# A change to a kernel

A Trainium2 kernel in raw Bass for eight cores. Each change is traced through the code before it is run; then its result is given, and at the end why.

## The inputs

From the reference program:

~~~python
kernel_name = 'mk_sandwich_d1_jaxref_2048_5f0d7f'
def setup_inputs(seed: int = 0):
    np.random.seed(seed)
    _w = jnp.asarray
    def _L0_attn_setup():
        import jax, jax.numpy as jnp
        import numpy as np
        import math
        D = 256
        N = 2048
        B = 8
        N_PLUS_1 = 2048
        key = jax.random.key(seed)
        k1, k2, k3, k4, k5 = jax.random.split(key, 5)
        scale = 1.0 / math.sqrt(D)
        return {'Z_in': jax.random.normal(k1, (B, D + 1, N), dtype=jnp.float32), 'A_l': jax.random.normal(k2, (D, D), dtype=jnp.float32) * scale, 'r_l': jax.random.normal(k3, (1,), dtype=jnp.float32), 'B_l': jax.random.normal(k4, (D, D), dtype=jnp.float32) * scale, 'C_l': jax.random.normal(k5, (D, D), dtype=jnp.float32) * scale}
    _L0_attn_in = _L0_attn_setup()
    def _L0_ffn_setup():
        import jax, jax.numpy as jnp
        import numpy as np
        HIDDEN = 2048
        INTER = 5632
        B, S = (2, 2048)
        def _ternary(key, shape):
            return jax.random.randint(key, shape, -1, 2).astype(jnp.float32)
        key = jax.random.key(seed)
        ks = jax.random.split(key, 7)
        x = jax.random.normal(ks[0], (B, S, HIDDEN), dtype=jnp.float32)
        gate_w = _ternary(ks[1], (INTER, HIDDEN))
        up_w = _ternary(ks[2], (INTER, HIDDEN))
        down_w = _ternary(ks[3], (HIDDEN, INTER))
        gate_s = jax.random.uniform(ks[4], (INTER,), minval=0.01, maxval=0.1, dtype=jnp.float32)
        up_s = jax.random.uniform(ks[5], (INTER,), minval=0.01, maxval=0.1, dtype=jnp.float32)
        down_s = jax.random.uniform(ks[6], (HIDDEN,), minval=0.01, maxval=0.1, dtype=jnp.float32)
        return {'x': x, 'gate_w': gate_w, 'up_w': up_w, 'down_w': down_w, 'gate_s': gate_s, 'up_s': up_s, 'down_s': down_s}
    _L0_ffn_in = _L0_ffn_setup()
    _d = {
        "L0_attn_Z_in": _L0_attn_in["Z_in"],
        "L0_attn_A_l": _L0_attn_in["A_l"],
        "L0_attn_r_l": _L0_attn_in["r_l"],
        "L0_attn_B_l": _L0_attn_in["B_l"],
        "L0_attn_C_l": _L0_attn_in["C_l"],
        "L0_ffn_gate_w": _L0_ffn_in["gate_w"],
        "L0_ffn_up_w": _L0_ffn_in["up_w"],
        "L0_ffn_down_w": _L0_ffn_in["down_w"],
        "L0_ffn_gate_s": _L0_ffn_in["gate_s"],
        "L0_ffn_up_s": _L0_ffn_in["up_s"],
        "L0_ffn_down_s": _L0_ffn_in["down_s"],
    }
    _x0 = _d["L0_attn_Z_in"]
    _d["L0_attn_Z_in"] = jax.random.normal(jax.random.fold_in(jax.random.key(seed), 1), (4, 2048, 2048), dtype=_x0.dtype)
    del _x0
    return _d
~~~

## The kernel

This version passes the check below. Parts that the changes do not touch are left out, as marked.

~~~python
from contextlib import ExitStack
import numpy as np
import ml_dtypes
import concourse.bass as bass
import concourse.mybir as mybir
from concourse.bass_utils import run_bass_kernel_spmd
F32 = mybir.dt.float32
BF16 = mybir.dt.bfloat16
AF = mybir.ActivationFunctionType
ALU = mybir.AluOpType
AX = mybir.AxisListType
P = 128
D = 2048
R = 1024
DT = R // P
NT = D // P
MQ = 512
NQ = D // MQ
J = 256
II = 5632
IT = II // P
HT = D // P
EPS = 1e-5
ORD = [2, 3, 0, 1, 4, 5, 6, 7]
BLKS = [4] * 9 + [8]
BASE = [sum(BLKS[:b]) for b in range(len(BLKS))]
NB = len(BLKS)
WS = 3
HS = 8
DS = 6
NM = IT
A11, A12, A21, A22, S1, S2, S4 = range(7)
S3 = A21
B11, B21, B12, B22, T1, T2, T4 = range(7)
T3 = B12
PROD = {1: (A11, B11), 2: (A12, B21), 3: (S4, B22), 4: (A22, T4),
        5: (S1, T1), 6: (S2, T2), 7: (S3, T3)}
C_RL, C_MK, C_OM, C_LM, C_GS, C_US = 0, 1, 9, 17, 18, 62
C_N = 106
ENGS = ("sync", "gpsimd", "scalar", "vector", "tensor")
OWN = {"scalar": "AC", "vector": "DV", "tensor": "PE"}
class Prog:
    def __init__(self, nc, es):
        self.nc, self.es = nc, es
        self.sems, self.count = {}, {}
        self.lists = {e: [] for e in ENGS}
    def bump(self, name, n):
        if name not in self.sems:
            self.sems[name] = self.es.enter_context(self.nc.semaphore(name))
            self.count[name] = 0
        self.count[name] += n
        return (name, self.count[name])
    def put(self, eng, fn, after=(), sem=None, n=1):
        tok = self.bump(sem, n) if sem else None
        self.lists[eng].append((tuple(after), fn, sem, n))
        return tok
    def pe(self, fn, after=(), sig=True):
        return self.put("tensor", fn, after, "PE" if sig else None)
    def dv(self, fn, after=()):
        return self.put("vector", fn, after, "DV")
    def ac(self, fn, after=()):
        return self.put("scalar", fn, after, "AC")
    def dma(self, eng, sem, out, in_, after=()):
        return self.put(eng, lambda e: e.dma_start(out, in_), after, sem, 16)
    def emit(self):
        with self.nc.Block() as blk:
            for ename in ENGS:
                def body(eng, ename=ename):
                    seen = {}
                    for after, fn, sem, n in self.lists[ename]:
                        for tok in after:
                            if tok is None:
                                continue
                            s, v = tok
                            if v > seen.get(s, 0):
                                eng.wait_ge(self.sems[s], v)
                                seen[s] = v
                        if fn is None:
                            continue
                        ins = fn(eng)
                        if sem is not None:
                            ins.then_inc(self.sems[sem], n)
                blk_fn = {"sync": blk.sync, "gpsimd": blk.gpsimd,
                          "scalar": blk.scalar, "vector": blk.vector,
                          "tensor": blk.tensor}[ename]
                blk_fn(body)
def build_nc():
    nc = bass.Bass("TRN2", target_bir_lowering=False,
                   dynamic_dma_scratch_size=4096)
    t_x = nc.dram_tensor("x", [R, D], F32, kind="ExternalInput")
    t_xtop = nc.dram_tensor("xtop", [J, D], F32, kind="ExternalInput")
    t_bc = nc.dram_tensor("bc", [P, 3, 2, J], F32, kind="ExternalInput")
    t_cpk = nc.dram_tensor("cpk", [P, C_N], F32, kind="ExternalInput")
    t_idm = nc.dram_tensor("idm", [P, 2, P], BF16, kind="ExternalInput")
    t_gu = nc.dram_tensor("gu", [NM, P, 4, R], F32, kind="ExternalInput")
    t_dw = nc.dram_tensor("dw", [II, D], F32, kind="ExternalInput")
    t_ds = nc.dram_tensor("dsr", [P, D], F32, kind="ExternalInput")
    t_y = nc.dram_tensor("y", [R, D], F32, kind="ExternalOutput")
    es = ExitStack()
    pg = Prog(nc, es)
    glob = ExitStack()
    def sb(name, shape, dtype=F32, stack=glob):
        return stack.enter_context(nc.sbuf_tensor(name, shape, dtype))
# ... lines 104 to 136 left out
    lnW = sb("lnW", [P, DT])
    rW = sb("rW", [P, DT])
    bW = sb("bW", [P, DT])
    nmW = sb("nmW", [P, DT])
    wpart = sb("wpart", [P, DT, NQ])
    qpart = sb("qpart", [P, DT, NQ])
    mqW = sb("mqW", [P, DT])
    qlast = sb("qlast", [P, 1])
    def views(size, *groups):
        out = []
        for group in groups:
            with ExitStack() as s:
                out.append([sb(n, sh, dt, s) for n, sh, dt in group])
        sb(f"hold{nc.sbuf_base}", [P, size // 4])
        return out
    ((vp, lc, pc), (stg,), (hdn, tmp, sg)) = views(
        28672,
        [("vp", [P, 2, D], F32), ("lc", [P, 2, D], BF16),
         ("pc", [P, D], BF16)],
        [("stg", [P, 3, 2, J], F32)],
        [("hdn", [P, HS, R], BF16), ("tmp", [P, 4, MQ], F32),
         ("sg", [P, 4, MQ], BF16)])
    ((att,), (acc,)) = views(
        65536, [("att", [P, NT, D], BF16)], [("acc", [P, DT, D], F32)])
    ((bop,), (_, bcb, amixb, gT, Xn, V), (x1r, junk)) = views(
        57344,
        [("bop", [P, 7, 8, MQ], BF16)],
        [("padA", [P, 32768 // 4], F32),
         ("bcb", [P, 2, 2, J], BF16), ("amixb", [P, 2, J], BF16),
         ("gT", [P, 2, J], BF16),
         ("Xn", [P, 2, D], BF16), ("V", [P, 2, D], BF16)],
        [("x1r", [P, 4, D], F32), ("junk", [P, D], BF16)])
    ((_, xT, xr), (wr, dwb), (dwx1, _, dsB, dwx0)) = views(
        67584,
        [("padB", [P, 22528 // 4], F32), ("xT", [P, 3, NT, P], BF16),
         ("xr", [P, 4, D], F32)],
        [("wr", [P, WS, 7, R], BF16), ("dwb", [P, DS, D], BF16)],
        [("dwx1", [P, D], BF16), ("padC", [P, 24576 // 4], F32),
         ("dsB", [P, D], F32), ("dwx0", [P, D], BF16)])
    psum = ExitStack()
    ps = psum.enter_context(nc.psum_tensor("ps", [P, 8, MQ], F32))
    def bank16(b):
        return ps[:, b, :].bitcast(BF16)
    T0B, TRB, LNB = (0, 1, 2, 3), (4, 5), (6, 7)
    tok_bank = {b: () for b in range(8)}
    XCUT = [(0, R), (R, D)]
    xtop_ld = {}
    for k, (lo, hi) in enumerate(XCUT):
        for jt in range(2):
            xtop_ld[(jt, k)] = pg.dma(
                "sync", f"xt{jt}{k}", xr[:, 2 + jt, lo:hi],
                t_xtop.ap()[jt * P:(jt + 1) * P, lo:hi])
    bc_t = pg.dma("gpsimd", "bc", bcb[:, :, :, :], t_bc.ap()[:, 0:2],
                  [xtop_ld[(0, 0)]])
    x_ld, spill, lnf_done, x1_tok = {}, {}, {}, {}
    xslot = [i % 4 for i in range(DT)]
    def load_x(i, after=()):
        dt = ORD[i]
        x_ld[i] = pg.dma("sync", f"xl{xslot[i]}", xr[:, xslot[i], :],
                         t_x.ap()[dt * P:(dt + 1) * P, :], after)
    load_x(0, [xtop_ld[(0, 1)]])
    idm_ld = pg.dma("sync", "idm", idm[:, :, :], t_idm.ap())
    cpk_ld = pg.dma("sync", "cpk", cpk[:, :], t_cpk.ap())
    load_x(1)
    amx_ld = pg.dma("sync", "amx", stg[:, 2, :, :], t_bc.ap()[:, 2])
    eps_t = pg.dv(lambda e: e.memset(eps_c[:, :], EPS))
    pg.ac(lambda e: e.activation(warm[:, :], eps_c[:, :], AF.Ln,
                                 bias=eps_c[:, :]), [eps_t])
    idle_t = pg.dv(lambda e: e.memset(att[:, NT - 1, 0:MQ], 0.0))
    def idle(n, after):
        for k in range(n):
            pg.pe(lambda e: e.matmul(
                ps[:, 3, :], att[:, NT - 1, 0:P], att[:, NT - 1, 0:MQ],
                start=True, stop=True), after if k == 0 else (), sig=False)
    idle(17, [idle_t, xtop_ld[(0, 0)]])
    g_t = []
    for kt in range(2):
        for it in range(2):
# ... lines 215 to 218 left out
        g_t.append(pg.ac(lambda e, kt=kt: e.copy(
            gT[:, kt, :], ps[:, LNB[kt], 0:J]), [t]))
        tok_bank[LNB[kt]] = (g_t[-1],)
    idle(8, [])
    for k, (lo, hi) in enumerate(XCUT):
        for jt in range(2):
            for c in range(lo // MQ, hi // MQ):
                t = pg.dv(lambda e, jt=jt, c=c: e.bn_stats(
                    bnx[:, jt, c, :], xr[:, 2 + jt, c * MQ:(c + 1) * MQ]),
                    [xtop_ld[(jt, k)]])
    for jt in range(2):
# ... lines 230 to 237 left out
    nb = pg.dv(lambda e: e.scalar_tensor_tensor(
        nbx[:, :], mvx[:, 1, 0:1], -1.0, rx[:, 1:2], ALU.mult, ALU.mult),
        [mvx_t, t])
    xn_t = {}
    for q in range(NQ):
        qs = slice(q * MQ, (q + 1) * MQ)
        xn_t[(0, q)] = pg.dv(lambda e, qs=qs: e.tensor_scalar(
            Xn[:, 0, qs], xr[:, 2, qs], mvx[:, 0, 0:1], rx[:, 0:1],
            ALU.subtract, ALU.mult), [t])
        xn_t[(1, q)] = pg.ac(lambda e, qs=qs: e.activation(
            Xn[:, 1, qs], xr[:, 3, qs], AF.Identity, scale=rx[:, 1:2],
            bias=nbx[:, :]), [nb])
    load_x(2, [xn_t[(0, 3)]])
# ... lines 251 to 253 left out
    def stats_chunk(i, c):
        sl = xslot[i]
        st_tok[i] = pg.dv(lambda e: e.bn_stats(
            bn6[:, c, :], xr[:, sl, c * MQ:(c + 1) * MQ]),
            [x_ld[i], st_tok.get(i - 1)])
    def stats_end(i):
        dt = ORD[i]
        t = pg.dv(lambda e: e.bn_aggr(
            mv1[:, dt, :], bn6[:, :, :].rearrange("p a b -> p (a b)")),
            [st_tok[i]])
        st_tok[i] = t
        nm_tok[i] = pg.dv(lambda e: e.tensor_scalar_mul(
            nmu1[:, dt:dt + 1], mv1[:, dt, 0:1], -1.0), [t])
        e1_tok[i] = pg.dv(lambda e: e.tensor_scalar(
            e1[:, dt:dt + 1], mv1[:, dt, 1:2], EPS, EPS, ALU.add, ALU.mult),
            [t])
    def prep_scale(i):
        dt = ORD[i]
        rl = cpk[:, C_RL:C_RL + 1]
        if dt < 2:
# ... lines 274 to 278 left out
            d = pg.dv(lambda e: e.tensor_tensor(
                sS[:, dt:dt + 1], sd1[:, dt:dt + 1],
                cpk[:, C_OM + dt:C_OM + dt + 1], ALU.mult), [a, cpk_ld])
            s_tok[i] = pg.dv(lambda e: e.scalar_tensor_tensor(
                sS[:, dt:dt + 1], cpk[:, C_MK + dt:C_MK + dt + 1], rl,
# ... lines 284 to 288 left out
    def prep_cast(i, half):
        dt, sl = ORD[i], xslot[i]
        hs = slice(half * R, (half + 1) * R)
        cast_tok[(i, half)] = pg.ac(lambda e: e.activation(
            pc[:, hs], xr[:, sl, hs], AF.Identity, bias=nmu1[:, dt:dt + 1]),
            [nm_tok[i], *pc_free])
    def evict(eng, out, in_, after):
        if eng == "scalar":
            return pg.ac(lambda e: e.copy(out, in_), after)
        return pg.dv(lambda e: e.tensor_copy(out, in_), after)
# ... lines 299 to 368 left out
        src = ps[:, bk - 1:bk + 1, :]
# ... lines 370 to 394 left out
    def epi(i, q):
        dt, bk, sl = ORD[i], t0_bank[(i, q)], xslot[i]
        qs = slice(q * MQ, (q + 1) * MQ)
        v_epi[(i, q)] = pg.dv(lambda e: e.scalar_tensor_tensor(
            vp[:, i % 2, qs], ps[:, bk, :], sS[:, dt:dt + 1], xr[:, sl, qs],
            ALU.mult, ALU.add, accum_out=nacc[:, dt, q:q + 1]),
            [t0_tok[(i, q)], s_tok[i], x1_tok.get(i - 2), *amx_t])
        tok_bank[bk] = (v_epi[(i, q)],)
    sq1_t, va_t, ra_t, sqb_t, ltr_t, lnfT_t = {}, {}, {}, {}, {}, {}
    bop_t = {}
    def square1(i, half):
        dt = ORD[i]
        hs = slice(half * R, (half + 1) * R)
        sq1_t[i] = pg.ac(lambda e: e.activation(
            lc[:, i % 2, hs], vp[:, i % 2, hs], AF.Square,
            accum_out=sq1[:, dt, half:half + 1]),
            [v_epi[(i, 2 * half + 1)], ltr_t.get(i - 2), sq1_t.get(i)])
    def norm_a_sum(i):
        dt = ORD[i]
        c = slice(dt, dt + 1)
        a = pg.dv(lambda e: e.reduce_sum(m1s[:, c], nacc[:, dt, :], AX.X),
                  [v_epi[(i, 3)]])
        va_t[i] = pg.dv(lambda e: e.scalar_tensor_tensor(
            va[:, c], m1s[:, c], -1.0 / (D * D), m1s[:, c],
            ALU.mult, ALU.mult), [a])
    def norm_a_var(i):
        dt = ORD[i]
        c = slice(dt, dt + 1)
        b = pg.dv(lambda e: e.reduce_sum(q1s[:, c], sq1[:, dt, :], AX.X),
                  [sq1_t[i]])
        ra_t[i] = pg.dv(lambda e: e.scalar_tensor_tensor(
            va[:, c], q1s[:, c], 1.0 / D, va[:, c], ALU.mult, ALU.add),
            [va_t[i], b])
    def norm_a_dv(i):
        norm_a_sum(i)
        norm_a_var(i)
    def norm_a_ac(i):
        dt = ORD[i]
        c = slice(dt, dt + 1)
        a = pg.ac(lambda e: e.activation(
            lnA[:, c], va[:, c], AF.Ln, bias=e1[:, c]), [ra_t[i], e1_tok[i]])
        ra_t[i] = pg.ac(lambda e: e.activation(
            rN[:, c], lnA[:, c], AF.Exp, scale=-0.5), [a])
    cn_t = {}
    def x1(i):
        dt, sl = ORD[i], xslot[i]
        c = slice(dt, dt + 1)
        x1_tok[i] = pg.dv(lambda e: e.scalar_tensor_tensor(
            xr[:, sl, :], vp[:, i % 2, :], rN[:, c], xr[:, sl, :],
            ALU.mult, ALU.add, accum_out=s2a[:, c]),
            [ra_t[i], sq1_t[i]])
        spill[i] = pg.dma("sync", f"sp{i}",
                          t_y.ap()[dt * P:(dt + 1) * P, :], xr[:, sl, :],
                          [x1_tok[i]])
    def square2(i):
        dt, sl = ORD[i], xslot[i]
        sqb_t[i] = pg.ac(lambda e: e.activation(
            lc[:, i % 2, :], xr[:, sl, :], AF.Square,
            accum_out=q2a[:, dt:dt + 1]), [x1_tok[i], sq1_t[i]])
    def norm_b_dv(i):
        dt = ORD[i]
        c = slice(dt, dt + 1)
        a = pg.dv(lambda e: e.scalar_tensor_tensor(
            vb[:, c], s2a[:, c], -1.0 / (D * D), s2a[:, c],
            ALU.mult, ALU.mult), [x1_tok[i]])
        cn_t[i] = pg.dv(lambda e: e.scalar_tensor_tensor(
            cN[:, c], m1s[:, c], -1.0 / D, rN[:, c], ALU.mult, ALU.mult),
            [ra_t[i]])
        sqb_t[i] = pg.dv(lambda e: e.scalar_tensor_tensor(
            vb[:, c], q2a[:, c], 1.0 / D, vb[:, c], ALU.mult, ALU.add),
            [a, sqb_t[i]])
    def norm_b_ac(i):
        dt, sl = ORD[i], xslot[i]
        c = slice(dt, dt + 1)
        a = pg.ac(lambda e: e.activation(
            lnB[:, c], vb[:, c], AF.Ln, bias=eps_c[:, :]), [sqb_t[i]])
        a = pg.ac(lambda e: e.activation(
            r2[:, c], lnB[:, c], AF.Exp, scale=-0.5), [a])
        b = pg.dv(lambda e: e.scalar_tensor_tensor(
            ng2[:, c], s2a[:, c], -1.0 / D, r2[:, c], ALU.mult, ALU.mult),
            [a])
        lnf_done[i] = pg.ac(lambda e: e.activation(
            lc[:, i % 2, :], xr[:, sl, :], AF.Identity, scale=r2[:, c],
            bias=ng2[:, c]), [b])
    def ltr(i):
# ... lines 480 to 491 left out
                       bop[:, (B11, B21, B12, B22)[g + 2 * (dt // 4)], :,
                           o:o + P],
                       bank16(bk).rearrange("p (k c) -> p k c", c=P), [t])
            tok_bank[bk] = (ev,)
            lnfT_t.setdefault(dt // 4, {})[g] = ev
        ltr_t[i] = t
        if dt >= 4 and i < DT - 2:
            t_sums(i)
    def t_sums(i):
        dt = ORD[i]
        o = (dt % 4) * P
        for out, in0, in1 in ((T1, B12, B11), (T2, B22, T1), (T4, B21, T2)):
            bop_t[out] = pg.dv(lambda e, out=out, in0=in0, in1=in1:
                               e.tensor_tensor(
                bop[:, out, :, o:o + P], bop[:, in0, :, o:o + P],
                bop[:, in1, :, o:o + P], ALU.subtract),
                [*lnfT_t[0].values(), *lnfT_t[1].values(),
                 bop_t.get(in1)])
    w_ld, dw_ld, w_free = {}, {}, {}
    def load_w(m, after=()):
        s = m % WS
        w_ld[m] = pg.dma("gpsimd", f"w{s}", wr[:, s, 0:4, :],
                         t_gu.ap()[m], after)
    def dw_at(gi):
        return {IT - 2: dwx0, IT - 1: dwx1}.get(gi, dwb[:, gi % DS, :])
    def load_dw(gi, after=()):
        dw_ld[gi] = pg.dma("gpsimd", f"d{gi % DS}", dw_at(gi)[:, :],
                           t_dw.ap()[gi * P:(gi + 1) * P, :], after)
    def t0_pe(i, q):
        for nt in range(NT):
            t0_mm(i, q, nt)
    def t0(i, q):
        t0_pe(i, q)
        epi(i, q)
    def chunks(i):
        return [lambda c=c: stats_chunk(i, c) for c in range(4)]
    def ends(i):
        stats_end(i)
        prep_scale(i)
    def amix_cast():
        amx_t.append(pg.ac(lambda e: e.copy(
            amixb[:, :, :], stg[:, 2, :, :]), [amx_ld]))
    def phase(q, side, ts):
        done = {t: 0 for t in ts}
        for nt in range(NT):
            score_mm(q, nt)
            for t in ts:
                i, tq, lo = t
                if nt >= lo:
                    upto = -(-(nt + 1 - lo) * NT // (NT - lo))
                    for k in range(done[t], upto):
                        t0_mm(i, tq, k)
                    done[t] = upto
            if nt % 2 == 1:
                for f in side.get(nt // 2, ()):
                    f()
    v_mm(0, (0, 1))
# ... lines 549 to 585 left out
    for i in range(2, DT):
# ... lines 587 to 607 left out
        t0_pe(i, 2)
        if i + 1 < DT:
            prep_tr(i + 1, (0,))
            for nt in range(4):
                t0_mm(i, 3, nt)
            prep_tr(i + 1, (1,))
        norm_b_dv(p)
        norm_b_ac(p)
        if i + 3 < DT:
            load_x(i + 3, [spill[p], lnf_done[p]])
        square1(i, 0)
        epi(i, 2)
        for nt in range(4 if i + 1 < DT else 0, NT):
            t0_mm(i, 3, nt)
        epi(i, 3)
        square1(i, 1)
    sl_t, hd_t, hd_gi, hd_last = {}, {}, {}, {}
    sg_free = {q: tuple(pc_free) for q in range(4)}
    acc_t = {}
    def silu(gi, q, src, after):
        sl_t[q] = pg.ac(lambda e: e.activation(
            sg[:, q, :], src, AF.Silu, scale=cpk[:, C_GS + gi:C_GS + gi + 1]),
            [*after, *sg_free[q]])
        return sl_t[q]
    def gated(gi, h, q, src, after):
        if gi < HS:
            free = x1_tok[6 + gi // 4]
        else:
            free = hd_last[gi - HS]
        t = pg.dv(lambda e: e.scalar_tensor_tensor(
            hdn[:, gi % HS, h * MQ:(h + 1) * MQ], src,
            cpk[:, C_US + gi:C_US + gi + 1], sg[:, q, :],
            ALU.mult, ALU.mult), [*after, sl_t[q], free])
        sg_free[q] = (t,)
        hd_gi[(gi, h)] = t
        return t
    def plain_pe(m, gi, h, bk):
        for ht in range(HT):
            t = pg.pe(lambda e, ht=ht: e.matmul(
                ps[:, bk, :],
                wr[:, m, gi * 2 + ht // 8, (ht % 8) * P:(ht % 8 + 1) * P],
                bop[:, (B11, B21, B12, B22)[2 * h + ht // 8], ht % 8, :],
                start=(ht == 0), stop=(ht == HT - 1)),
                [w_ld[m], *lnfT_t[h].values(), *tok_bank[bk]]
                if ht == 0 else (), sig=(ht == HT - 1))
        w_free[m] = t
        return t
    def plain_post(m, gi, h, bk, t):
        f = gated if m else silu_of
        tok_bank[bk] = (f(gi, h, 2 + gi, ps[:, bk, :], [t]),)
    def silu_of(gi, h, q, src, after):
        return silu(gi, q, src, after)
    RING, CB = (4, 6, 7), 5
    cmb, st, tmp_free, tmp_n = {}, {}, {}, [0]
    def combos(m):
        u = wr[:, m % WS, :, :]
        def one(out, in0, in1, op, *needs):
            def f():
                cmb[(m, out)] = pg.dv(lambda e: e.tensor_tensor(
                    u[:, out, :], u[:, in0, :], u[:, in1, :], op),
                    [w_ld[m], *(cmb[(m, n)] for n in needs)])
            return f
        return [one(S1, A21, A22, ALU.add),
                one(S2, S1, A11, ALU.subtract, S1),
                one(S4, A12, S2, ALU.subtract, S2),
                one(S3, A11, A21, ALU.subtract)]
    def copied(m, name, bk, t):
        k = tmp_n[0] % 4
        tmp_n[0] += 1
        c = pg.ac(lambda e: e.copy(tmp[:, k, :], ps[:, bk, :]),
                  [t, *tmp_free[k]])
        st[(m, name)] = (k, c)
        tok_bank[bk] = (c,)
    def joined_up(m, name, bk, t, li, h):
        k, c = st[(m, name)]
        a = pg.dv(lambda e: e.tensor_tensor(
            tmp[:, k, :], tmp[:, k, :], ps[:, bk, :], ALU.add), [t, c])
        tok_bank[bk] = (a,)
        tmp_free[k] = (used(m, li, h, tmp[:, k, :], a),)
    def used(m, li, h, src, after):
        gi, q = 2 * (m // 2) + li, 2 * li + h
        if m % 2 == 0:
            return silu(gi, q, src, [after])
        return gated(gi, h, q, src, [after])
    def product(m, k):
        a_bk = RING[2 * (m - 2) % 3]
        b_bk = RING[(2 * (m - 2) + 1) % 3]
        bk = {2: CB, 5: b_bk, 3: b_bk}.get(k, a_bk)
        ws, bs = PROD[k]
        need = [w_ld[m], *tok_bank[bk], cmb.get((m, ws)), bop_t.get(bs),
                *(lnfT_t[bs // 2].values() if bs < T1 and k != 7 else ())]
        for c in range(8):
            t = pg.pe(lambda e, c=c: e.matmul(
                ps[:, bk, :], wr[:, m % WS, ws, c * P:(c + 1) * P],
                bop[:, bs, c, :], start=(k in (1, 2, 5) and c == 0),
                stop=(c == 7), skip_group_check=(k not in (1, 2))),
                need if c == 0 else (), sig=(c == 7))
        if k == 1:
            copied(m, "P1", bk, t)
        elif k == 2:
            joined_up(m, "P1", bk, t, 0, 0)
        elif k == 6:
            copied(m, "U2", bk, t)
        elif k == 5:
            st[(m, "P5")] = t
            tok_bank[bk] = (t,)
        elif k == 7:
            copied(m, "U3", bk, t)
            joined_up(m, "U3", b_bk, st[(m, "P5")], 1, 1)
        elif k == 4:
            tok_bank[bk] = (used(m, 1, 0, ps[:, bk, :], t),)
        else:
            joined_up(m, "U2", bk, t, 0, 1)
            w_free[m] = t
    part_t = {}
    def acc_part(tt, ks, banks, name):
        src = ps[:, banks[0]:banks[-1] + 1, :].rearrange("p a b -> p (a b)")
        acc_t[(tt, name)] = pg.dv(lambda e: e.tensor_tensor(
            acc[:, tt, ks], acc[:, tt, ks], src, ALU.add),
            [part_t[banks[-1] % 4], acc_t[tt]])
        for bk in banks:
            tok_bank[bk] = (acc_t[(tt, name)],)
    def down_mm(b, tt, banks, order, sig):
        for k, (li, hc) in enumerate(order):
            gi = BASE[b] + li
            w = [hd_gi[(gi, tt // 4)], dw_ld[gi]]
            if li == 0:
                w += tok_bank[banks[hc]]
            t = pg.pe(lambda e, gi=gi, li=li, hc=hc: e.matmul(
                ps[:, banks[hc], :],
                hdn[:, gi % HS, tt * P:(tt + 1) * P],
                dw_at(gi)[:, hc * MQ:(hc + 1) * MQ],
                start=(li == 0), stop=(li == BLKS[b] - 1)), w,
                sig=(k == len(order) - 1 or sig(li, hc)))
            part_t[hc] = t
        return t
    def acc_add(b, tt, banks, t):
        src = ps[:, banks[0]:banks[0] + 4, :]
        dst = acc[:, tt, :].rearrange("p (a b) -> p a b", b=MQ)
        if b == 0:
            acc_t[tt] = pg.dv(lambda e: e.tensor_copy(dst, src), [t])
        else:
            acc_t[tt] = pg.dv(lambda e: e.tensor_tensor(
                dst, dst, src, ALU.add), [t, acc_t[tt]])
        for bk in banks:
            tok_bank[bk] = (acc_t[tt],)
    def never(li, hc):
        return False
    def down(b, tt):
        nb = BLKS[b]
        t = down_mm(b, tt, (0, 1, 2, 3),
                    [(li, hc) for li in range(nb) for hc in range(4)], never)
        if tt == DT - 1:
            for li in range(nb):
                hd_last[BASE[b] + li] = t
        acc_add(b, tt, (0, 1, 2, 3), t)
    last = DT - 1
# ... lines 765 to 779 left out
    ltr(last)
    t_sums(last)
    tmp_free[0] = tmp_free[1] = (ltr_t[6],)
    tmp_free[2] = tmp_free[3] = (ltr_t[7],)
    product(2, 1)
    product(2, 2)
    for gi in range(4):
        i = 5 + gi // 2
        load_dw(gi, [spill[i], lnf_done[i]])
    for n, (m, gi) in enumerate(((0, 0), (0, 1), (1, 0), (1, 1))):
        t = plain_pe(m, gi, 1, n)
        plain_post(m, gi, 1, n, t)
        if n == 1:
            load_w(3, [w_free[0]])
            for f in combos(2):
                f()
    bop_t[T3] = pg.dv(lambda e: e.tensor_tensor(
        bop[:, T3, :, :], bop[:, B22, :, :], bop[:, B12, :, :], ALU.subtract),
        [w_free[1], *lnfT_t[1].values()])
    load_w(4, [w_free[1]])
    for m in range(2, NM):
        b = next(k for k in range(NB) if 2 * (m // 2) < BASE[k] + BLKS[k])
        n = m - BASE[b]
        cs = combos(m + 1) if m + 1 < NM else [lambda: None] * 4
        n_d = (0, 3, 3, 2)[n] if 0 < b and n < 4 else 0
        done = (0, 0, 3, 6, 8)[min(n, 4)]
        product(m, 6)
        cs[0]()
        product(m, 5)
        cs[1]()
        if n_d:
            down(b - 1, done)
        product(m, 7)
        cs[2]()
        if m + 1 < NM:
            product(m + 1, 1)
            if n_d == 3:
                down(b - 1, done + 1)
            product(m, 4)
            cs[3]()
            product(m + 1, 2)
            if n_d:
                down(b - 1, done + n_d - 1)
            product(m, 3)
            if m + 3 < NM:
                load_w(m + 3, [w_free[m]])
            if m == 2:
                for gi in range(4, DS):
                    load_dw(gi, [spill[7], lnf_done[7]])
        if b > 0 and n == 3:
            for li in range(BLKS[b - 1]):
                gi = BASE[b - 1] + li + DS
                if gi < BASE[-1] + 2:
                    load_dw(gi, [hd_last[gi - DS]])
        if m == NM - 4:
            for gi in range(BASE[-1] + 2, IT - 2):
                load_dw(gi, [hd_last[gi - DS]])
        if m == NM - 3:
            load_dw(IT - 2, [w_free[NM - 3]])
            ds_ld = pg.dma("sync", "dsb", dsB[:, :], t_ds.ap(),
                           [w_free[NM - 3]])
        if m == NM - 2:
            load_dw(IT - 1, [w_free[NM - 2]])
    b = NB - 1
    inv = {dt: i for i, dt in enumerate(ORD)}
    t = down_mm(b, 0, (0, 1, 2, 3),
                [(li, hc) for li in range(6) for hc in range(4)], never)
    product(NM - 1, 4)
    product(NM - 1, 3)
    t = down_mm(b, 0, (0, 1, 2, 3),
                [(li, hc) for li in (6, 7) for hc in range(4)], never)
    acc_add(b, 0, (0, 1, 2, 3), t)
    x1_at = {0: 0, 2: 1, 6: 2, 7: 3}
    x1_ld = {}
    for tt, s in x1_at.items():
        lo = 3 * MQ if tt == 6 else 0
        x1_ld[tt] = pg.dma("sync", f"xo{tt}", x1r[:, s, lo:],
                           t_y.ap()[tt * P:(tt + 1) * P, lo:],
                           [spill[inv[tt]], w_free[NM - 1]])
    by_bank = [(li, hc) for hc in range(4) for li in range(BLKS[b])]
    w_t, sq_t, mq_t, vw_t, nm_t, rw_t, bw_t, nrm_t = ({} for _ in range(8))
    LAST = DT - 1
    def scaled(tt, ks, s, name):
        w_t[(tt, name)] = pg.dv(lambda e: e.scalar_tensor_tensor(
            acc[:, tt, ks], acc[:, tt, ks], 1.0, dsB[:, ks], ALU.mult,
            ALU.mult, accum_out=s), [acc_t[(tt, name)], ds_ld])
    def squares(tt, ks, s, name):
        sq_t[(tt, name)] = pg.ac(lambda e: e.activation(
            junk[:, ks], acc[:, tt, ks], AF.Square, accum_out=s),
            [w_t[(tt, name)], junk_t[0], w_free[NM - 1]])
        junk_t[0] = sq_t[(tt, name)]
    def means(tt):
        c = slice(tt, tt + 1)
        nm_t[tt] = pg.put("gpsimd", lambda e: e.tensor_scalar_mul(
            nmW[:, c], wsum[:, c], -1.0 / D), [w_t[(tt, None)]], "GP")
        a = pg.put("gpsimd", lambda e: e.tensor_tensor(
            mqW[:, c], nmW[:, c], nmW[:, c], ALU.mult), [nm_t[tt]], "GP")
        mq_t[tt] = pg.put("gpsimd", lambda e: e.tensor_scalar(
            vw[:, c], mqW[:, c], -1.0, EPS, ALU.mult, ALU.add), [a], "GP")
    def rstd(tt):
        c = slice(tt, tt + 1)
        n = len(PIECES.get(tt, (0,)))
        a = mq_t[tt]
        for k in range(n - 1 if tt < LAST else 0):
            a = pg.ac(lambda e, k=k: e.activation(
                vw[:, c], qpart[:, tt, k:k + 1], AF.Identity, scale=1.0 / D,
                bias=vw[:, c]), [a, sq_t[(tt, k)]])
        q = (qlast[:, :] if tt == LAST else
             qpart[:, tt, n - 1:n] if n > 1 else wsq[:, c])
        a = pg.ac(lambda e: e.activation(
            lnW[:, c], q, AF.Ln, scale=1.0 / D, bias=vw[:, c]),
            [a, sq_t[(tt, n - 1 if n > 1 else None)]])
        rw_t[tt] = pg.ac(lambda e: e.activation(
            rW[:, c], lnW[:, c], AF.Exp, scale=-0.5), [a])
        bw_t[tt] = pg.ac(lambda e: e.activation(
            bW[:, c], nmW[:, c], AF.Identity, scale=rW[:, c],
            bias=cN[:, c]), [nm_t[tt], rw_t[tt], cn_t[inv[tt]]])
    def normed(tt, lo=0, hi=D):
        c, ks = slice(tt, tt + 1), slice(lo, hi)
        nrm_t[tt] = pg.ac(lambda e: e.activation(
            acc[:, tt, ks], acc[:, tt, ks], AF.Identity,
            scale=rW[:, c], bias=bW[:, c]), [bw_t[tt]])
    def add_up(tt, hi=D):
        pg.put("gpsimd", lambda e: e.dma_start(
            t_y.ap()[tt * P:(tt + 1) * P, :hi], acc[:, tt, :hi],
            accum_op=ALU.add), [nrm_t[tt], spill[inv[tt]]], "ya", 16)
    def store(tt, lo, hi):
        ks = slice(lo, hi)
        d = pg.dv(lambda e: e.tensor_tensor(
            acc[:, tt, ks], acc[:, tt, ks], x1r[:, x1_at[tt], ks], ALU.add),
            [nrm_t[tt], x1_ld[tt]])
        pg.dma("sync", f"y{lo // MQ}", t_y.ap()[tt * P:(tt + 1) * P, ks],
               acc[:, tt, ks], [d])
    def joined(tt):
        n = len(PIECES[tt])
        t = None
        for k in range(1, n):
            in0 = wpart[:, tt, 0:1] if k == 1 else wsum[:, tt:tt + 1]
            t = pg.put("gpsimd", lambda e, k=k, in0=in0: e.tensor_tensor(
                wsum[:, tt:tt + 1], in0, wpart[:, tt, k:k + 1], ALU.add),
                [w_t[(tt, n - 1)], t], "GP")
        w_t[(tt, None)] = t
        means(tt)
    def joined_last(tt):
        c = slice(tt, tt + 1)
        a = pg.dv(lambda e: e.reduce_sum(
            wsum[:, c], wpart[:, tt, :], AX.X), [w_t[(tt, 3)]])
        b = pg.dv(lambda e: e.reduce_sum(
            wsq[:, c], qpart[:, tt, :], AX.X), [sq_t[(tt, 2)], eps_q])
        a2 = pg.dv(lambda e: e.scalar_tensor_tensor(
            vw[:, c], wsum[:, c], -1.0 / (D * D), wsum[:, c],
            ALU.mult, ALU.mult), [a])
        mq_t[tt] = pg.dv(lambda e: e.scalar_tensor_tensor(
            vw[:, c], wsq[:, c], 1.0 / D, vw[:, c], ALU.mult, ALU.add),
            [a2, b])
        nm_t[tt] = pg.dv(lambda e: e.tensor_scalar_mul(
            nmW[:, c], wsum[:, c], -1.0 / D), [a])
    def whole(tt):
        acc_t[(tt, None)] = acc_t[tt]
        scaled(tt, slice(0, D), wsum[:, tt:tt + 1], None)
        squares(tt, slice(0, D), wsq[:, tt:tt + 1], None)
        means(tt)
    two, four = ((0, 1), (2, 3)), ((0, 0), (1, 1), (2, 2), (3, 3))
    PIECES = {3: two, 4: two, 5: two, 6: ((0, 1), (2, 2), (3, 3)), 7: four}
    def cols(tt, j):
        lo, hi = PIECES[tt][j]
        return slice(lo * MQ, (hi + 1) * MQ)
    def taken(tt, j):
        lo, hi = PIECES[tt][j]
        acc_part(tt, cols(tt, j),
                 [4 * (tt % 2) + k for k in range(lo, hi + 1)], j)
    def summed(tt, j):
        scaled(tt, cols(tt, j), wpart[:, tt, j:j + 1], j)
        q = (qlast[:, :] if (tt, j) == (LAST, 3) else
             qpart[:, tt, j:j + 1])
        squares(tt, cols(tt, j), q, j)
    eps_q = pg.dv(lambda e: e.memset(qpart[:, LAST, 3:4], EPS * D))
    junk_t = [None]
    for tt in range(DT):
        banks = (0, 1, 2, 3) if tt % 2 == 0 else (4, 5, 6, 7)
        if tt > 0:
            ends_at = [hi for lo, hi in PIECES.get(tt, ())]
            t = down_mm(b, tt, banks, by_bank,
                        lambda li, hc: hc in ends_at and li == BLKS[b] - 1)
        if tt not in PIECES:
            if tt > 0:
                acc_add(b, tt, banks, t)
                rstd(tt - 1)
            whole(tt)
            if tt > 0:
                normed(tt - 1)
            if tt == 2:
                add_up(1)
                store(0, 0, R)
                store(0, R, D)
            continue
        taken(tt, 0)
        summed(tt, 0)
        if tt in (4, 5):
            store(2, (tt - 4) * R, (tt - 3) * R)
        taken(tt, 1)
        rstd(tt - 1)
        if tt < LAST:
            normed(tt - 1)
            summed(tt, 1)
            for j in range(2, len(PIECES[tt])):
                taken(tt, j)
                summed(tt, j)
            joined(tt)
            if tt > 3:
                add_up(tt - 1)
    tt = LAST
    summed(tt, 1)
    normed(tt - 1, 0, 3 * MQ)
    add_up(tt - 1, 3 * MQ)
    for j in (2, 3):
        taken(tt, j)
        summed(tt, j)
    joined_last(tt)
    rstd(tt)
    c = slice(tt - 1, tt)
    nrm_t[tt - 1] = pg.dv(lambda e: e.tensor_scalar(
        acc[:, tt - 1, 3 * MQ:], acc[:, tt - 1, 3 * MQ:], rW[:, c], bW[:, c],
        ALU.mult, ALU.add), [bw_t[tt - 1], sq_t[(tt - 1, 2)]])
    store(tt - 1, 3 * MQ, D)
    for k in range(4):
        normed(tt, k * MQ, (k + 1) * MQ)
        store(tt, k * MQ, (k + 1) * MQ)
    pg.put("sync", None,
           [(n, pg.count[n]) for n in ("ya", "y0", "y1", "y2", "y3")])
    pg.emit()
    psum.close()
    glob.close()
    es.close()
    return nc
def kernel(L0_attn_Z_in, L0_attn_A_l, L0_attn_r_l, L0_attn_B_l, L0_attn_C_l,
           L0_ffn_gate_w, L0_ffn_up_w, L0_ffn_down_w, L0_ffn_gate_s,
           L0_ffn_up_s, L0_ffn_down_s):
    f32 = np.float32
    Z = np.asarray(L0_attn_Z_in, dtype=f32)
    A_l = np.asarray(L0_attn_A_l, dtype=f32)
    r_l = np.asarray(L0_attn_r_l, dtype=f32)
    B_l = np.asarray(L0_attn_B_l, dtype=f32)
    C_l = np.asarray(L0_attn_C_l, dtype=f32)
    gate_w = np.asarray(L0_ffn_gate_w, dtype=f32)
    up_w = np.asarray(L0_ffn_up_w, dtype=f32)
    down_w = np.asarray(L0_ffn_down_w, dtype=f32)
    gate_s = np.asarray(L0_ffn_gate_s, dtype=f32)
    up_s = np.asarray(L0_ffn_up_s, dtype=f32)
    down_s = np.asarray(L0_ffn_down_s, dtype=f32)
    def pack_w(w):
        return w.T.reshape(HT, P, IT, P).transpose(2, 1, 0, 3).reshape(
            IT, P, D)
    def two(m):
        return m.reshape(2, P, J).transpose(1, 0, 2)
    gu = np.stack([pack_w(gate_w), pack_w(up_w)])
    gu = np.ascontiguousarray(
        gu.reshape(2, IT // 2, 2, P, D).transpose(1, 0, 3, 2, 4)).reshape(
            NM, P, 4, R)
    dw = np.ascontiguousarray(down_w.T)
    ds = np.ascontiguousarray(np.broadcast_to(down_s.reshape(1, D), (P, D)))
# ... lines 1041 to 1043 left out
    for c in range(8):
        b, h = c // 2, c % 2
        xr = np.ascontiguousarray(Z[b, h * R:(h + 1) * R, :])
        xtop = np.ascontiguousarray(Z[b, :J, :])
        amix = A_l.T if h == 0 else np.zeros((J, J), f32)
# ... lines 1049 to 1057 left out
        cpk[P - 1, C_LM] = 0.0
        cpk[:, C_GS:C_GS + IT] = gate_s.reshape(IT, P).T
        cpk[:, C_US:C_US + IT] = up_s.reshape(IT, P).T
        idm = np.stack([eye, eye * (0.0 if h == 0 else 1.0)], axis=1)
        in_maps.append({
            "x": xr, "xtop": xtop, "bc": bc, "cpk": cpk,
            "idm": np.ascontiguousarray(idm).astype(ml_dtypes.bfloat16),
            "gu": gu, "dw": dw, "dsr": ds,
# ... lines 1066 to 1068 left out
    for c in range(8):
        b, h = c // 2, c % 2
        out[b, h * R:(h + 1) * R, :] = res.results[c]["y"]
    return out
~~~

## The check

Each version is built for the chip and then run in the instruction-level simulator with its race detector on. The run must end, and the outputs must be finite and agree with the reference within bounds. A version can fail by a data race, a semaphore race, a deadlock, NaN or inf, wrong values, a read of memory that it has not written, or a refusal by the build. The simulator fills memory that was never written with NaN and refuses most reads of bytes that still belong to an earlier tile. The race detector takes semaphore waits and drains, with what follows from them, as order. Queue order serves between TensorE's matmuls and transposes, except in the row-tile case below; on another engine it does not order a compute instruction's write after an earlier compute instruction's read, whatever the distance. It also counts as data races, when nothing orders them, two engines on one PSUM bank and 32-partition quadrant, reads included; two matmuls from different row tiles of one tiling mode into one bank and quadrant; and two Pool instructions in which different Q7 cores both read or both write the same 16 partitions, the cores being counted from each operand's start partition. A wait on an engine's compute instruction covers its earlier compute instructions. Most reads of SBUF or PSUM bytes last written under another tensor's name are refused, padding included.

## Change 1, to the kernel above

~~~diff
--- before.py
+++ after.py
@@ -22,7 +22,7 @@
 HT = D // P
 EPS = 1e-5
 ORD = [2, 3, 0, 1, 4, 5, 6, 7]
-BLKS = [4] * 9 + [8]
+BLKS = [6] + [4] * 7 + [10]
 BASE = [sum(BLKS[:b]) for b in range(len(BLKS))]
 NB = len(BLKS)
 WS = 3
@@ -166,13 +166,14 @@
          ("gT", [P, 2, J], BF16),
          ("Xn", [P, 2, D], BF16), ("V", [P, 2, D], BF16)],
         [("x1r", [P, 4, D], F32), ("junk", [P, D], BF16)])
-    ((_, xT, xr), (wr, dwb), (dwx1, _, dsB, dwx0)) = views(
+    ((_, xT, xr), (wr, dwb), (dwy, dsB, hdy, _, dwx, hdx)) = views(
         67584,
         [("padB", [P, 22528 // 4], F32), ("xT", [P, 3, NT, P], BF16),
          ("xr", [P, 4, D], F32)],
         [("wr", [P, WS, 7, R], BF16), ("dwb", [P, DS, D], BF16)],
-        [("dwx1", [P, D], BF16), ("padC", [P, 24576 // 4], F32),
-         ("dsB", [P, D], F32), ("dwx0", [P, D], BF16)])
+        [("dwy", [P, D], BF16), ("dsB", [P, D], F32),
+         ("hdy", [P, R], BF16), ("padC", [P, 14336 // 4], F32),
+         ("dwx", [P, 3, D], BF16), ("hdx", [P, R], BF16)])
     psum = ExitStack()
     ps = psum.enter_context(nc.psum_tensor("ps", [P, 8, MQ], F32))
     def bank16(b):
@@ -513,7 +514,9 @@
         w_ld[m] = pg.dma("gpsimd", f"w{s}", wr[:, s, 0:4, :],
                          t_gu.ap()[m], after)
     def dw_at(gi):
-        return {IT - 2: dwx0, IT - 1: dwx1}.get(gi, dwb[:, gi % DS, :])
+        if gi == IT - 1:
+            return dwy
+        return dwx[:, gi - (IT - 4), :] if gi >= IT - 4 else dwb[:, gi % DS, :]
     def load_dw(gi, after=()):
         dw_ld[gi] = pg.dma("gpsimd", f"d{gi % DS}", dw_at(gi)[:, :],
                            t_dw.ap()[gi * P:(gi + 1) * P, :], after)
@@ -629,13 +632,17 @@
             sg[:, q, :], src, AF.Silu, scale=cpk[:, C_GS + gi:C_GS + gi + 1]),
             [*after, *sg_free[q]])
         return sl_t[q]
+    def hd_at(gi):
+        return {IT - 2: hdx, IT - 1: hdy}.get(gi, hdn[:, gi % HS, :])
     def gated(gi, h, q, src, after):
         if gi < HS:
             free = x1_tok[6 + gi // 4]
         else:
-            free = hd_last[gi - HS]
+            free = hd_last.get(gi - HS)
+            if gi >= IT - 2:
+                free = w_free[NM - 3 + gi % 2]
         t = pg.dv(lambda e: e.scalar_tensor_tensor(
-            hdn[:, gi % HS, h * MQ:(h + 1) * MQ], src,
+            hd_at(gi)[:, h * MQ:(h + 1) * MQ], src,
             cpk[:, C_US + gi:C_US + gi + 1], sg[:, q, :],
             ALU.mult, ALU.mult), [*after, sl_t[q], free])
         sg_free[q] = (t,)
@@ -735,7 +742,7 @@
                 w += tok_bank[banks[hc]]
             t = pg.pe(lambda e, gi=gi, li=li, hc=hc: e.matmul(
                 ps[:, banks[hc], :],
-                hdn[:, gi % HS, tt * P:(tt + 1) * P],
+                hd_at(gi)[:, tt * P:(tt + 1) * P],
                 dw_at(gi)[:, hc * MQ:(hc + 1) * MQ],
                 start=(li == 0), stop=(li == BLKS[b] - 1)), w,
                 sig=(k == len(order) - 1 or sig(li, hc)))
@@ -801,8 +808,9 @@
         b = next(k for k in range(NB) if 2 * (m // 2) < BASE[k] + BLKS[k])
         n = m - BASE[b]
         cs = combos(m + 1) if m + 1 < NM else [lambda: None] * 4
-        n_d = (0, 3, 3, 2)[n] if 0 < b and n < 4 else 0
-        done = (0, 0, 3, 6, 8)[min(n, 4)]
+        plan = (2, 3, 3, 0) if b == 1 else (0, 3, 3, 2)
+        n_d = plan[n] if 0 < b and n < 4 else 0
+        done = sum(plan[:n])
         product(m, 6)
         cs[0]()
         product(m, 5)
@@ -832,29 +840,29 @@
                 if gi < BASE[-1] + 2:
                     load_dw(gi, [hd_last[gi - DS]])
         if m == NM - 4:
-            for gi in range(BASE[-1] + 2, IT - 2):
+            for gi in range(BASE[-1] + 2, IT - 4):
                 load_dw(gi, [hd_last[gi - DS]])
         if m == NM - 3:
-            load_dw(IT - 2, [w_free[NM - 3]])
-            ds_ld = pg.dma("sync", "dsb", dsB[:, :], t_ds.ap(),
-                           [w_free[NM - 3]])
+            for gi in range(IT - 4, IT - 1):
+                load_dw(gi, [w_free[NM - 3]])
         if m == NM - 2:
             load_dw(IT - 1, [w_free[NM - 2]])
+            ds_ld = pg.dma("sync", "dsb", dsB[:, :], t_ds.ap(),
+                           [w_free[NM - 2]])
     b = NB - 1
     inv = {dt: i for i, dt in enumerate(ORD)}
     t = down_mm(b, 0, (0, 1, 2, 3),
-                [(li, hc) for li in range(6) for hc in range(4)], never)
+                [(li, hc) for li in range(8) for hc in range(4)], never)
     product(NM - 1, 4)
     product(NM - 1, 3)
     t = down_mm(b, 0, (0, 1, 2, 3),
-                [(li, hc) for li in (6, 7) for hc in range(4)], never)
+                [(li, hc) for li in (8, 9) for hc in range(4)], never)
     acc_add(b, 0, (0, 1, 2, 3), t)
-    x1_at = {0: 0, 2: 1, 6: 2, 7: 3}
+    x1_at = {4: 0, 5: 1, 6: 2, 7: 3}
     x1_ld = {}
     for tt, s in x1_at.items():
-        lo = 3 * MQ if tt == 6 else 0
-        x1_ld[tt] = pg.dma("sync", f"xo{tt}", x1r[:, s, lo:],
-                           t_y.ap()[tt * P:(tt + 1) * P, lo:],
+        x1_ld[tt] = pg.dma("sync", f"xo{tt}", x1r[:, s, :],
+                           t_y.ap()[tt * P:(tt + 1) * P, :],
                            [spill[inv[tt]], w_free[NM - 1]])
     by_bank = [(li, hc) for hc in range(4) for li in range(BLKS[b])]
     w_t, sq_t, mq_t, vw_t, nm_t, rw_t, bw_t, nrm_t = ({} for _ in range(8))
@@ -968,15 +976,10 @@
             whole(tt)
             if tt > 0:
                 normed(tt - 1)
-            if tt == 2:
-                add_up(1)
-                store(0, 0, R)
-                store(0, R, D)
+                add_up(tt - 1)
             continue
         taken(tt, 0)
         summed(tt, 0)
-        if tt in (4, 5):
-            store(2, (tt - 4) * R, (tt - 3) * R)
         taken(tt, 1)
         rstd(tt - 1)
         if tt < LAST:
@@ -986,22 +989,22 @@
                 taken(tt, j)
                 summed(tt, j)
             joined(tt)
-            if tt > 3:
+            if tt - 1 not in x1_at:
                 add_up(tt - 1)
+            else:
+                store(tt - 1, 0, R)
+                store(tt - 1, R, D)
     tt = LAST
+    normed(tt - 1)
     summed(tt, 1)
-    normed(tt - 1, 0, 3 * MQ)
-    add_up(tt - 1, 3 * MQ)
-    for j in (2, 3):
-        taken(tt, j)
-        summed(tt, j)
+    taken(tt, 2)
+    summed(tt, 2)
+    store(tt - 1, 0, R)
+    taken(tt, 3)
+    summed(tt, 3)
     joined_last(tt)
     rstd(tt)
-    c = slice(tt - 1, tt)
-    nrm_t[tt - 1] = pg.dv(lambda e: e.tensor_scalar(
-        acc[:, tt - 1, 3 * MQ:], acc[:, tt - 1, 3 * MQ:], rW[:, c], bW[:, c],
-        ALU.mult, ALU.add), [bw_t[tt - 1], sq_t[(tt - 1, 2)]])
-    store(tt - 1, 3 * MQ, D)
+    store(tt - 1, R, D)
     for k in range(4):
         normed(tt, k * MQ, (k + 1) * MQ)
         store(tt, k * MQ, (k + 1) * MQ)
~~~

### Trace

1. Hunks in order.
- `BLKS = [6] + [4] * 7 + [10]`: BASE = 0, 6, 10, 14, 18, 22, 26, 30, 34; NB = 9; sum 44 = IT.
- Third view of the 67584-byte region: `dwy, dsB, hdy, padC, dwx, hdx` replace `dwx1, padC, dsB, dwx0`.
- `dw_at`: gi 43 → `dwy`, 40..42 → `dwx`, else `dwb[gi % 6]`.
- `hd_at`: 42 → `hdx`, 43 → `hdy`; `gated` takes `hd_last.get(gi - HS)`, and `w_free[41 + gi % 2]` for gi ≥ 42.
- `down_mm` reads `hd_at(gi)`.
- `plan` sets how `down(b-1, ·)` spreads over m.
- Tail `load_dw` ranges; `ds_ld` moves to `w_free[42]` (semaphores `d*`, `dsb`).
- First tile of the last block: li 0..7, then 8, 9; `x1_at` = {4,5,6,7}, whole rows.
- Epilogue: `add_up` for tiles 0..3, `store` for 4..7 (`ya`, `y0`..`y3`).

2. Layout in bytes. A `wr` slot is 7·1024·2 = 14336; slots start at 0, 14336, 28672; `dwb` at 43008, 4096 per slot, end 67584. New view: `dwy` 0–4096, `dsB` 4096–12288, `hdy` 12288–14336, `padC` 14336–28672, `dwx` 28672–40960, `hdx` 40960–43008. So `dwy`, `dsB`, `hdy` lie in slot 0 (last m = 42), `dwx`, `hdx` in slot 2 (last m = 41), and slot 1 (m = 43) and `dwb` are untouched. The total does not grow.

3. Order of those overlays. `dwx` loads wait `w_free[41]`; `dwy` and `dsB` wait `w_free[42]`. `w_free[m]` is the last matmul of `product(m, 3)`, the last reader of the slot, and it follows matmuls that waited on `cmb[(m, ·)]`, so the combo writes are covered. `gated(42)` waits `w_free[41 + 0]` and `gated(43)` waits `w_free[42]`. The first call for gi 42 is `product(43, 2)` in iteration 42, when `w_free[41]` exists; the first for gi 43 is `product(43, 7)` in iteration 43, when `w_free[42]` exists. Both halves of `hdx` and `hdy` are written by `gated` under those names, and `down_mm` waits `hd_gi`.

4. Where `gated(gi, h)` is emitted, for odd m: (m−1, 0) in iteration m−1 through `product(m, 2)`; (m, 1) at `product(m, 7)`; (m, 0) at `product(m, 4)`; (m−1, 1) at `product(m, 3)`.

5. Block 0 (gi 0..5), b = 1, m = 6..9, plan (2, 3, 3, 0). m = 6: `down(0,0)`, `down(0,1)`; m = 7: tt 2, 3, 4; m = 8: tt 5, 6, 7; m = 9: none. All of gi 0..5 are gated by the end of iteration 5. `hd_last[0..5]` is set at `down(0,7)` in iteration 8, after `product(9, 2)`.

6. Is `hd_last` present when slot 0 is reused? Iteration 8 runs:
`product(m + 1, 2)` then `if n_d: down(b - 1, done + n_d - 1)`.
`product(9, 2)` calls `joined_up(9, "P1", …, 0, 0)`, then `used`, m odd, `gated(8, 0)`. It writes `hdn[:, 0, 0:512]`. `hd_last[0]` is not yet set, so `.get` returns None and no wait is emitted. With the old blocks gi 8 was first gated in iteration 8 while `down(0,7)` had been emitted in iteration 7, so the key existed; the difference comes from the change.

7. Who still reads `hdn[:, 0, 0:512]`? `down(0, tt)` reads columns tt·128..(tt+1)·128, so columns 0:512 belong to tt 0..3. Those were emitted on TensorE in iterations 6 and 7. `gated(8,0)` waits on `a`, the add that waited on `t` of `product(9, 2)`, a TensorE instruction later than `down(0,3)`; the check takes a wait on an engine's compute instruction to cover its earlier compute instructions. The later `down(0,7)` reads columns 896:1024, outside the write. The missing token is harmless here. `gated(9,1)` and `gated(8,1)` fall in iteration 9, where `hd_last[1]` and `hd_last[0]` exist.

8. Middle block, b = 2, m = 10..13, plan (0, 3, 3, 2), downs of gi 6..9: m = 11 tt 0, 1, 2; m = 12 tt 3, 4, 5; m = 13 `down(1,6)`, no middle call, `down(1,7)`. Gates: (10,0) in iteration 10 needs `hd_last[2]`, present; (11,·) needs 3; (12,0) needs 4; (13,·) needs 5. (14,0) is in iteration 14 and needs `hd_last[6]`, set in iteration 13. Present throughout.

9. Last block, m = 34..43. Downs of gi 30..33 run at m = 35..37, setting `hd_last[30..33]` in iteration 37. (38,0) in iteration 38 needs 30; (41,·) needs 33. gi 34..41 take slots 2..7, 0, 1, all distinct. For n ≥ 4, `n_d` = 0 and `plan[:n]` is a harmless slice.

10. `dwb` ring. m = 9: gi 6..11 load after `hd_last[0..5]`. Block 1 needs 6..9 at m = 11. m = 13: gi 12..15 after `hd_last[6..9]`; block 2 needs 10..13 at m = 15. m = 33 (b = 7): gi 32..35, all below 36, after `hd_last[26..29]`. m = 37: gi 36..39 fail `gi < 36`. m = 40: `range(36, 40)` after `hd_last[30..33]`. gi 34..39 take slots 4, 5, 0, 1, 2, 3. Block 0's `dw_ld[4]`, `dw_ld[5]` come at m = 2, before m = 6.

11. Semaphores `d{gi % 6}`. gi 40 shares `d4` with gi 34, gi 41 shares `d5` with 35, gi 42 shares `d0` with 36, gi 43 shares `d1` with 37. Loads 34 and 35 are issued at m = 33, after `hd_last[28]`, `hd_last[29]`. Their first waiter is `w = [hd_gi[(gi, tt // 4)], dw_ld[gi]]` in the `down_mm(b, 0, …)` after the loop. Load 40 waits only `w_free[41]`, a TensorE token earlier than that `down_mm`; the gpsimd queue never waits on a `d` semaphore. So nothing orders the completion of load 34 before the issue of load 40. `d4` gets 16 from each of gi 4, 10, 16, 22, 28, 34 (96), then 40 (112). The wait `d4 >= 96` can be met by increments of load 40. The Trainium skill, "DMA: Bandwidth & Descriptors", warns that two DMAs in flight on one semaphore can fill each other's count.

12. That count must be set against the passing code. There BASE[-1] = 36: loads 36..41 precede, then `load_dw(42)` on `d0` after `w_free[41]`, while load 36 on `d0` (issued at m = 35) is first waited after the loop. The shape is the same, so some rule must have ordered it. The candidate: between load 36 and `w_free[41]` lie `load_w` DMAs on the same gpsimd queue, all 128-partition over 16 engines, which TensorE waits on; the same page says the increment is a strongly ordered write landing after that engine's earlier writes. In the old code load 37 (m = 35) and 43 also had such loads between.

13. Does that cover hold now? Loads 34, 35 (m = 33) are followed by `load_w(37..43)`, waited by TensorE before `w_free[41]` up to `w_ld[42]`: covered as before. Loads 36..39 are now emitted at m = 40, after `load_w(43)`, the last weight load. Load 42 on `d0` follows load 36 with only loads 37..41 between, and waits `w_free[41]`, which depends on none of them. Load 43 on `d1` follows load 37 likewise after `w_free[42]`. No wait that covers load 36 or 37 lies between them. The wait `d0 >= 112` (gi 0, 6, …, 36 = 7·16) at li = 2 can be met partly by load 42's increments. In the old code the m = 40 loads were 38..41 on `d2`..`d5`, none reused afterwards. This exposure is new.

14. Epilogue. `add_up` covers 0, 1 (whole branch), 2 (tt = 3), 3 (tt = 4), each after `normed`; `store` covers 4, 5, 6, 7. `normed(6)` waits `bw_t[6]`, which follows `rstd(6)` and its waits on all `sq_t[(6, ·)]`, so the removed wait is covered. `x1r` loads wait `w_free[43]`. `y0`, `y2` are waited only at their final totals. li 0..7 before `product(43, 4)` needs gi ≤ 41, all gated; li 8, 9 need (42,0), (43,0), present.

15. Weighing. Space, names, values and the `.get` gap close. The open fault is step 13: loads 36 and 42 on `d0`, and 37 and 43 on `d1`, unordered, with TensorE waiting at the lower count. The uncertainty is how the detector treats the similar pair in the passing code. The forecast is a semaphore race at the first post-loop `down_mm`.

Verdict before the run: it fails with a semaphore race (chance of passing: 42 in 100).

### Result

The version failed with a semaphore race.

~~~text
SemaphoreRace: PE (I-7675) waits for semaphore $126 d0 >= 112, which can be met by Pool (I-259) (incremented it to 112) and also by Pool (I-266) (incremented it to 128): on hardware the wait may pass after either.
~~~

## Trying a fix

Step 13 found it: `d0 >= 112` is load 36's total, and the Pool increment to 128 is load 42's. Loads 37 and 43 repeat this on `d1`. The last four tiles need their own semaphores, which removes the shared counts without delaying any load.

~~~diff
--- before.py
+++ after.py
@@ -519,5 +519,6 @@
         return dwx[:, gi - (IT - 4), :] if gi >= IT - 4 else dwb[:, gi % DS, :]
     def load_dw(gi, after=()):
-        dw_ld[gi] = pg.dma("gpsimd", f"d{gi % DS}", dw_at(gi)[:, :],
+        dw_ld[gi] = pg.dma("gpsimd", f"d{gi if gi >= IT - 4 else gi % DS}",
+                           dw_at(gi)[:, :],
                            t_dw.ap()[gi * P:(gi + 1) * P, :], after)
     def t0_pe(i, q):
~~~

Loads 40 to 43 move to `d40` to `d43`, each waited at 16, so `d0` ends at 112 and nothing can fill load 36's count. Each earlier reuse of a `d` semaphore waits for `hd_last`, after TensorE has waited for the previous load. Four more semaphores stay inside the 256 on the core, of which some are reserved, and no bytes move. The remaining risk is a fault in the new overlays or the epilogue stores that this race hid; steps 3 and 14 speak against one. Chance of passing: 88 in 100.

The patched version passed the check.

The run confirms that separate semaphores for loads 40 to 43 remove the race, in the check and not on a chip. The patch cures the fault, adds no wait and keeps the whole change. "The last four tiles need their own semaphores" goes too far: by step 13, loads 40 and 41 were already covered, and no run tested them apart. No other printed place needs mending.

## Why change 1 failed

A wait for at least a count races with an increment that it did not count when that increment can fill the count in place of one that it counted, and is ordered neither after the wait nor after the increments that the wait counted. The change issued loads 36 and 37 at m = 40, after `load_w(43)`, so nothing ordered load 42 after load 36 or after the wait for it. In the passing kernel `load_w(39)` to `load_w(43)` stood between load 36 and load 42 on the gpsimd queue, and TensorE waited for the first four before `w_free[41]`. That this queue position was the order the check took is inferred. On a chip an unfinished `dwb` slot could be read.

The trace in hindsight. The forecast was right, and step 13 decided it. Step 12 places loads 36 and 37 of the passing kernel correctly at m = 35: there b = 8 and n == 3, and `BASE[b - 1] + li + DS` gives 34..37, all below 38. The cover it proposes is an inference, but the message agrees with it: the wait on `d4` for load 34 comes earlier in the same `down_mm`, and the one reported is on `d0`. Step 11 goes too far in "nothing orders the completion of load 34 before the issue of load 40"; step 13 corrects it, since `load_w(37)` to `load_w(42)` follow load 34 and TensorE waits on them before `w_free[41]`. The same cover makes step 11's "The wait `d4 >= 96` can be met by increments of load 40" false. The `d1` pair 37 and 43 was not reported; the patched version separates it by the same line. No second fault showed in the overlays or the epilogue, as steps 3 and 14 had argued.

To carry over. When a change adds or moves a DMA on a shared semaphore, list that semaphore's loads in their new order. Check that each later load's increments are ordered after the wait for the earlier load, or after the increments that this wait counts. A DMA that moves past others in its queue can lose an order that they gave it.
